# A change to a kernel

A Trainium2 kernel in raw Bass. Each change is traced through the code before it is run; then its result is given, and at the end why.

## The inputs

From the reference program:

~~~python
kernel_name = 'mk_sandwich_d1_jaxref_r4_4ada02'
~~~

The reference program's inputs, by name, type and shape:

~~~text
L0_attn_x: float32 [2, 2048, 256]
L0_attn_g: float32 [1]
L0_attn_uv_w: float32 [1152, 256]
L0_attn_gamma: float32 [2, 128]
L0_attn_beta: float32 [2, 128]
L0_attn_w_rel: float32 [511]
L0_attn_o_w: float32 [256, 512]
L0_attn_res_scale: float32 [256]
L0_ffn_gate_weight: float32 [32, 256]
L0_ffn_e_score_correction_bias: float32 [32]
L0_ffn_experts_gate_up: float32 [32, 256, 256]
L0_ffn_experts_down: float32 [32, 256, 128]
L0_ffn_shared_gate_w: float32 [256, 256]
L0_ffn_shared_up_w: float32 [256, 256]
L0_ffn_shared_down_w: float32 [256, 256]
~~~

## The kernel

This version passes the check below. Parts that the changes do not touch are left out, as marked.

~~~python
from contextlib import ExitStack
import concourse.bass as bass
from concourse import mybir
F32 = mybir.dt.float32
F32R = mybir.dt.float32r
BF16 = mybir.dt.bfloat16
I32, U32 = mybir.dt.int32, mybir.dt.uint32
ALU = mybir.AluOpType
ACT = mybir.ActivationFunctionType
AX_X = mybir.AxisListType.X
P = 128
EPS = 1e-5
EPS_WEIGHT_SUM = 1e-20
ROUTED_SCALE = 2.5
TOP_GROUPS, TOP_EXPERTS = 4, 6
# ... lines 16 to 20 left out
class Steps:
    def __init__(self, engine, sem, base=0, settled=None):
        self.engine, self.sem, self.base, self.n, self.settled = engine, sem, base, 0, settled
    def then(self, instruction):
        instruction.then_inc(self.sem, 1)
        self.n += 1
        self.engine.wait_ge(self.sem, self.base + self.n)
        if self.settled:
            self.settled(self.engine)
def gau_moe_sandwich(nc, x, g, uv_wT, gamma, beta, w_rel, o_wT, res_scale, gate_wT, gate_bias,
                     gate_up_wT, down_wT, rope_cos, rope_sin, identity, earlier,
                     place_of_token, region_start, unit_multiples, unit_numbers, fill_rows, out):
    T, D = x.shape
    L = rope_cos.shape[1]
# ... lines 35 to 37 left out
    I = gate_up_wT.shape[2] // 2
    N_ROUTED = GROUPS * PER_GROUP
    BATCH = T // L
    BLK = 512
    TB = BLK // P
    NBLK = T // BLK
    NBB = L // BLK
    NJ = L // P
    NT = T // P
    DC, EC = D // P, E // P
    SCORE_SCALE = float(S) ** -0.5
    R = L // NBB - 1
    BIASED = [j for j in range(NJ) if j * P - (L - 1) + L - 1 < R - 1]
    BIAS = BLK + (len(BIASED) - 1) * P
# ... lines 52 to 57 stand in the diff
        return bass.AP(ap.tensor, 0, [[0, P], [1, n]])
    with ExitStack() as whole:
        def tensor(stack, name, shape, dtype=F32):
            return stack.enter_context(nc.sbuf_tensor(name, shape, dtype))
        def sem(stack, name):
            return stack.enter_context(nc.semaphore(name))
        waits_settled = sem(whole, "waits_settled")
        def settled(engine):
            engine.sem_inc(waits_settled, 1)
        bank = [whole.enter_context(nc.psum_tensor(f"bank{n}", [P, BLK], F32)) for n in range(8)]
        ident = tensor(whole, "ident", [P, P])
        minus_half = tensor(whole, "minus_half", [P, TB])
        with ExitStack() as attn:
            sb = lambda name, shape, dtype=F32: tensor(attn, name, shape, dtype)
            uv_w = [sb(f"uv_w_{h}", [P, DC, 2 * E + S], F32R) for h in ("hi", "lo")]
            o_w = [sb(f"o_w_{h}", [P, EC, D], F32R) for h in ("hi", "lo")]
# ... lines 74 to 76 left out
            res_all = sb("res_all", [P, D])
# ... lines 78 to 81 left out
            with ExitStack() as st:
                uv_raw = tensor(st, "uv_raw", [P, DC, 2 * E + S])
                o_raw = tensor(st, "o_raw", [P, EC, D])
                w_loaded, small_loaded = sem(st, "w_loaded"), sem(st, "small_loaded")
                w_hi_ready, w_lo_ready = sem(st, "w_hi_ready"), sem(st, "w_lo_ready")
                SMALL = 11
                with nc.Block() as block:
                    @block.sync
                    def _(sp):
                        sp.dma_start(uv_raw[:], uv_wT.rearrange("(c p) n -> p c n", p=P)).then_inc(w_loaded, 16)
                        sp.dma_start(o_raw[:], o_wT.rearrange("(c p) n -> p c n", p=P)).then_inc(w_loaded, 16)
# ... lines 93 to 101 left out
                        for dst, src in small:
                            sp.dma_start(dst, src).then_inc(small_loaded, 16)
                        assert len(small) == SMALL
                    @block.scalar
                    def _(act):
                        act.wait_ge(w_loaded, 32)
# ... lines 108 to 112 left out
                    def _(dve):
                        dve.wait_ge(small_loaded, 16 * SMALL)
# ... lines 115 to 118 left out
                        dve.wait_ge(w_loaded, 32)
# ... lines 120 to 127 left out
            qT = [sb(f"qT_{h}", [P, L], F32R) for h in ("hi", "lo")]
            kT = [sb(f"kT_{h}", [P, L], F32R) for h in ("hi", "lo")]
            u_blk = sb("u_blk", [P, EC, BLK])
            pair = [sb(f"pair_{h}", [P, EC, BLK], F32R) for h in ("hi", "lo")]
            x_in = sb("x_in", [P, TB, D])
            x_res = sb("x_res", [P, TB, D])
            mean1, rstd1 = sb("mean1", [P, NT]), sb("rstd1", [P, NT])
# ... lines 135 to 142 left out
            s_f32 = sb("s_f32", [P, 2, BLK])
            s_hi = [sb(f"s_hi{n}", [P, BLK], F32R) for n in range(2)]
            s_lo = [sb(f"s_lo{n}", [P, BLK], F32R) for n in range(2)]
            post = sb("post", [P, D])
            stats2, mv2, rstd2 = sb("stats2", [P, 6]), sb("mv2", [P, 2]), sb("rstd2", [P, 1])
# ... lines 148 to 154 stand in the diff
            AHEAD = 9
            Z = {n: sem(attn, n) for n in ready + ahead + stored}
            N_GROUPS = 2 * EC + 1
            block = attn.enter_context(nc.Block())
            @block.sync
            def _(sp):
# ... lines 161 to 164 left out
                def load_block(n, a):
                    sp.wait_ge(Z["x_turned"], DC * n + AHEAD)
                    sp.dma_start(x_in[:], blocks(x)[n]).then_inc(Z["x_loaded"], 16)
                    sp.wait_ge(Z["qk_lo_ready"], 2 * n + AHEAD)
                    sp.dma_start(cos_blk[:], rope_cos[:, bass.ds(a * BLK, BLK)]).then_inc(Z["rope_loaded"], 16)
                    sp.dma_start(sin_blk[:], rope_sin[:, bass.ds(a * BLK, BLK)]).then_inc(Z["rope_loaded"], 16)
# ... lines 171 to 173 left out
                def load_residual(I):
                    sp.wait_ge(Z["x1_stored"], 16 * I + 16)
                    sp.dma_start(x_res[:], blocks(x)[I]).then_inc(Z["xres_loaded"], 16)
                def store_x1(I):
                    sp.wait_ge(Z["x1_ready"], TB * (I + 1) + AHEAD)
                    sp.dma_start(blocks(x1_dram)[I], x_res[:]).then_inc(Z["x1_stored"], 16)
                with sp.Fori(0, BATCH) as bt:
                    with sp.Fori(0, NBB) as a:
# ... lines 182 to 194 stand in the diff
                    step = Steps(pool, Z["pool_ln_step"], n * 6, settled)
                    pool.wait_ge(Z["stats_ready"], n + 1)
                    settled(pool)
                    step.then(pool.tensor_scalar(norm_tmp[:, 0, :], mv1[:, :, 1], EPS, None, ALU.add))
                    pool.tensor_tensor(rstd_blk[:], norm_tmp[:, 0, :], minus_half[:], ALU.pow)
                    step.then(pool.tensor_tensor(norm_tmp[:, 1, :], mv1[:, :, 1], half[:], ALU.pow))
                    step.then(pool.tensor_tensor(norm_tmp[:, 0, :], norm_tmp[:, 1, :], rstd_blk[:], ALU.mult))
                    step.then(pool.tensor_scalar(norm_tmp[:, 0, :], norm_tmp[:, 0, :], EPS, None, ALU.max))
                    step.then(pool.tensor_tensor(norm_tmp[:, 1, :], norm_tmp[:, 0, :], minus_one[:], ALU.pow))
                    step.then(pool.tensor_tensor(norm_tmp[:, 0, :], norm_tmp[:, 1, :], rstd_blk[:], ALU.mult))
                    pool.tensor_scalar(norm_scale[:], norm_tmp[:, 0, :], g_all[:, 0:1], None,
                                       ALU.mult).then_inc(Z["norm_ready"], 1)
                def rotate_k(n):
                    step = Steps(pool, Z["pool_k_step"], n * 2)
                    pool.wait_ge(Z["proj_taken"], N_GROUPS * n + TB + 1 + AHEAD)
                    pool.wait_ge(Z["rope_loaded"], 32 * n + 32)
                    settled(pool)
                    pool.tensor_scalar(k_tmp[:, 0, :], base[:, 0, :], gam[:, 1:2], bet[:, 1:2], ALU.mult, ALU.add)
                    step.then(pool.tensor_scalar(k_tmp[:, 1, :], base[:, 1, :], gam[:, 3:4], bet[:, 3:4],
                                                 ALU.mult, ALU.add))
# ... lines 215 to 218 left out
                def post_rstd(I):
                    for t in range(TB):
                        step = Steps(pool, Z["pool_post_step"], I * TB + t)
# ... lines 222 to 224 left out
                        pool.tensor_tensor(rstd2[:], mv2[:, 1:2], minus_half[:, 0:1],
                                           ALU.pow).then_inc(Z["rstd2_ready"], 1)
# ... lines 227 to 235 left out
            def _(pe):
                xT = [h[:, 0:DC, :] for h in pair]
                def project_block(n):
                    pe.wait_ge(Z["xn_ready"], n + 1)
                    for c in range(DC):
# ... lines 241 to 243 left out
                        last.then_inc(Z["x_turned"], 1)
# ... lines 245 to 310 left out
            def _(act):
                def take_projections(n, a):
                    for c in range(DC):
                        act.wait_ge(Z["x_turned"], DC * n + c + 1 + AHEAD)
# ... lines 315 to 372 left out
            def _(dve):
                def block_stats(n):
# ... lines 375 to 381 left out
                    last.then_inc(Z["stats_ready"], 1)
                def normalise_block(n):
# ... lines 384 to 388 left out
                    tiles = bass.ds(n * TB, TB)
                    dve.tensor_copy(mean1[:, tiles], mv1[:, :, 0])
                    dve.tensor_copy(rstd1[:, tiles], rstd_blk[:]).then_inc(Z["ln1_kept"], 1)
                    dve.wait_ge(Z["ln1_kept"], n + 1)
                    settled(dve)
                def split_block(n, a, prefetch):
                    for c in range(DC):
                        dve.wait_ge(Z["xT_hi_ready"], DC * n + c + 1)
                        dve.tensor_tensor(pair[1][:, c, :], bank[6 + c][:], pair[0][:, c, :].bitcast(F32),
                                          ALU.subtract).then_inc(Z["xT_lo_ready"], 1)
                    for t in range(TB):
                        dve.wait_ge(Z["v_hi_ready"], TB * n + t + 1)
                        dve.tensor_tensor(v[1][:, a * TB + t, :], v_f32[:, t % 2, :],
                                          v[0][:, a * TB + t, :].bitcast(F32), ALU.subtract).then_inc(Z["v_lo_ready"], 1)
                    if prefetch:
                        block_stats(n + 1)
                    step = Steps(dve, Z["dve_q_step"], n * 2)
# ... lines 406 to 417 left out
                    dve.tensor_tensor(qT[1][:, cols], q_tmp[:, 0, :], qT[0][:, cols].bitcast(F32),
                                      ALU.subtract).then_inc(Z["qk_lo_ready"], 1)
                    dve.wait_ge(Z["k_hi_ready"], n + 1)
                    dve.tensor_tensor(kT[1][:, cols], k_tmp[:, 0, :], kT[0][:, cols].bitcast(F32),
                                      ALU.subtract).then_inc(Z["qk_lo_ready"], 1)
# ... lines 423 to 430 left out
                def split_scores(I, j):
# ... lines 432 to 434 left out
                    dve.tensor_tensor(s_lo[j % 2][:], s_f32[:, j % 2, :], s_hi[j % 2][:].bitcast(F32),
                                      ALU.subtract).then_inc(Z["s_lo_ready"], 1)
                def post_sum(I, t):
                    step = Steps(dve, Z["dve_post_step"], (I * TB + t) * 4)
# ... lines 439 to 451 left out
                    dve.bn_aggr(mv2[:], stats2[:]).then_inc(Z["stats2_ready"], 1)
                def post_norm(I, t):
                    step = Steps(dve, Z["dve_post_step"], (I * TB + t) * 4 + 3)
# ... lines 455 to 457 left out
                def query_block(I, bt, first, biased):
# ... lines 459 to 469 left out
                    for e in range(EC):
                        dve.tensor_tensor(u_blk[:, e, :], u_blk[:, e, :], bank[e][:], ALU.mult).then_inc(Z["gated"], 1)
                    for e in range(EC):
                        dve.wait_ge(Z["gated_hi"], EC * I + e + 1)
                        dve.tensor_tensor(pair[1][:, e, :], u_blk[:, e, :], pair[0][:, e, :].bitcast(F32),
                                          ALU.subtract).then_inc(Z["gated_lo"], 1)
                with dve.Fori(0, BATCH) as bt:
                    block_stats(bt * NBB)
                    normalise_block(bt * NBB)
                    with dve.Fori(0, NBB - 1) as a:
                        split_block(bt * NBB + a, a, True)
                    split_block(bt * NBB + NBB - 1, NBB - 1, False)
                    query_block(bt * NBB, bt, True, [])
                    with dve.Fori(1, NBB - 1) as ib:
                        query_block(bt * NBB + ib, bt, False, [])
                    query_block(bt * NBB + NBB - 1, bt, False, BIASED)
# ... lines 486 to 501 stand in the diff
        more_units = tensor(whole, "more_units", [P, 1], I32)
        with ExitStack() as route:
            sb = lambda name, shape, dtype=F32: tensor(route, name, shape, dtype)
            gate_w = [sb(f"gate_w_{h}", [P, DC, P], F32R) for h in ("hi", "lo")]
            gate_raw = sb("gate_raw", [P, DC, P])
            sh_raw = sb("sh_raw", [P, 2, DC + 1, 2 * I])
            sh_w = [sb(f"sh_w_{h}", [P, 2, DC + 1, 2 * I], F32R) for h in ("hi", "lo")]
            bias_all = sb("bias_all", [P, N_ROUTED])
            first_place = sb("first_place", [P, NT])
            region_all = sb("region_all", [P, N_ROUTED])
            before = sb("before", [P, P], BF16)
            ones = sb("ones", [P, P], BF16)
# ... lines 514 to 519 stand in the diff
            rstd3, shift3 = sb("rstd3", [P, NT]), sb("shift3", [P, NT])
            scoreT = sb("scoreT", [P, BLK])
            score = sb("score", [P, TQ, N_ROUTED])
            sfc, r1, r2, r3, r4 = [sb(f"route{n}", [P, TQ, N_ROUTED]) for n in range(5)]
            grp = [sb(f"grp{n}", [P, TQ, GROUPS]) for n in range(5)]
            top8 = sb("top8", [P, TQ, 8])
            few = sb("few", [P, 3, TQ])
            weight = sb("weight", [P, TQ, N_ROUTED])
            chosen_bf = sb("chosen_bf", [P, TQ, N_ROUTED], BF16)
            count = sb("count", [P, N_ROUTED])
            count2 = sb("count2", [P, N_ROUTED])
            over = sb("over", [P, N_ROUTED, T // N_UNIT])
# ... lines 532 to 541 stand in the diff
                xT_hi_ready xT_lo_ready logits_ready sigmoid_ready score_turned ranks_ready placed
# ... lines 543 to 562 stand in the diff
                    e = N_ROUTED + h
# ... lines 564 to 589 stand in the diff
                    for t in range(TQ):
                        for c in range(slots_of):
                            pool.indirect_dma_start(rows_dram, bass.IndirectOffsetOnAxis(
                                ap=row_index[k][:, t, c:c + 1], axis=0), token_rows[k][:, t, :], None
                            ).then_inc(F[dma[t % 2]], 16)
                            if c == 2 and t >= 1:
                                landed(q, t - 1)
                    landed(q, TQ - 1)
                def landed(q, t):
                    pool.wait_ge(F[dma[t % 2]], 16 * slots_of * (TQ // 2 * q + t // 2 + 1))
                    pool.sem_inc(F["row_free"], 1)
                with pool.Fori(0, NQ // 2) as h:
# ... lines 602 to 604 left out
            def _(pe):
                def shared_up(h):
                    for part in range(2):
# ... lines 608 to 611 left out
                def token_block(q, k, b):
                    n = q * 2 + b
                    pe.wait_ge(F["xf_ready"], n + 1)
                    for c in range(DC):
                        for t in range(TB):
                            last = pe.transpose(bank[6 + c][:, t * P:(t + 1) * P],
                                                token_rows[k][:, b * TB + t, c * P:(c + 1) * P], ident[:])
                        last.then_inc(F["x_turned"], 1)
                    pe.wait_ge(F["xT_hi_ready"], DC * (n + 1))
                    pe.wait_ge(F["xT_lo_ready"], DC * (n + 1))
                    for c in range(DC):
                        last = product(pe, bank[5][:], [h[:, c, :] for h in gate_w],
                                       [h[:, c, :] for h in xT], c == 0, c == DC - 1)
                    last.then_inc(F["logits_ready"], 1)
                    shared_up(0)
                    pe.wait_ge(F["sigmoid_ready"], n + 1)
                    pe.wait_ge(F["ranks_taken"], q + AHEAD)
                    settled(pe)
                    for t in range(TB):
                        at = (b * TB + t) * N_ROUTED
                        last = pe.transpose(bank[4][:, at:at + N_ROUTED],
                                            scoreT[0:N_ROUTED, t * P:(t + 1) * P], ident[0:N_ROUTED, 0:N_ROUTED])
                    last.then_inc(F["score_turned"], 1)
                    pe.wait_ge(F["product_ready"], 2 * n + 1)
                    shared_up(1)
                    pe.wait_ge(F["act_hi"], 2 * n + 2)
                    pe.wait_ge(F["act_lo"], 2 * n + 2)
                    pe.wait_ge(F["sh_taken"], 2 * n + AHEAD)
                    for t in range(TB):
                        o = bank[2 + t // 2][:, (t % 2) * D:(t % 2 + 1) * D]
                        for h in range(2):
                            last = product(pe, o, [a[:, t * P:(t + 1) * P] for a in act_pair[h]],
                                           [w[:, h, DC, :] for w in sh_w], h == 0, h == 1)
                    last.then_inc(F["sh_ready"], 1)
# ... lines 646 to 656 left out
                pe.wait_ge(F["w_hi"], 1)
                pe.wait_ge(F["w_lo"], 1)
                pe.wait_ge(F["consts"], 1)
# ... lines 660 to 665 left out
            def _(act):
                def normalise(q, k, b):
                    n = q * 2 + b
                    act.wait_ge(F["row_free"], TQ * (q - 1) + AHEAD)
                    for t in range(TB):
                        tile = bass.ds(n * TB + t, 1)
                        last = act.activation(token_rows[k][:, b * TB + t, 0:D], x1[:, n * TB + t, :], ACT.Identity,
                                              bias=shift3[:, tile], scale=rstd3[:, tile])
                    last.then_inc(F["xf_ready"], 1)
                def token_block(q, k, b):
                    n = q * 2 + b
                    normalise(q, k, b)
                    for c in range(DC):
                        act.wait_ge(F["x_turned"], DC * n + c + 1)
                        act.activation(xT[0][:, c, :], bank[6 + c][:], ACT.Copy).then_inc(F["xT_hi_ready"], 1)
                    act.wait_ge(F["logits_ready"], n + 1)
                    act.activation(scoreT[:], bank[5][:], ACT.Sigmoid).then_inc(F["sigmoid_ready"], 1)
                    for h in range(2):
                        act.wait_ge(F["up_ready"], 2 * n + h + 1)
                        act.activation(act_f32[:, h, :], bank[0][:], ACT.Silu).then_inc(F["silu_ready"], 1)
                        act.wait_ge(F["product_ready"], 2 * n + h + 1)
                        act.activation(act_pair[h][0][:], act_f32[:, h, :], ACT.Copy).then_inc(F["act_hi"], 1)
                    act.wait_ge(F["sh_ready"], n + 1)
# ... lines 689 to 716 stand in the diff
                    while d < width:
                        dve.tensor_copy(b[..., 0:d], a[..., 0:d])
                        step.then(dve.tensor_tensor(b[..., d:], a[..., d:], a[..., 0:width - d], ALU.add))
                        a, b, d = b, a, 2 * d
                    return a, b
                def choose(step, value, at, k, width, out_, bufs, counts):
                    above, equal, run, other = bufs
                    at_all = at.to_broadcast([P, TQ, width])
# ... lines 725 to 728 left out
                    step.then(dve.tensor_scalar(counts, counts, -1.0, float(k), ALU.mult, ALU.add))
                    run, other = prefix(step, run, other, width)
                    step.then(dve.tensor_tensor(other, run, counts.unsqueeze(2).to_broadcast([P, TQ, width]),
                                                ALU.is_le))
                    step.then(dve.tensor_tensor(other, other, equal, ALU.mult))
                    step.then(dve.tensor_tensor(out_, other, above, ALU.add))
                def token_block(n):
                    for c in range(DC):
                        dve.wait_ge(F["xT_hi_ready"], DC * n + c + 1)
                        dve.tensor_tensor(xT[1][:, c, :], bank[6 + c][:], xT[0][:, c, :].bitcast(F32),
                                          ALU.subtract).then_inc(F["xT_lo_ready"], 1)
                    for h in range(2):
                        dve.wait_ge(F["silu_ready"], 2 * n + h + 1)
                        dve.tensor_tensor(act_f32[:, h, :], act_f32[:, h, :], bank[1][:],
                                          ALU.mult).then_inc(F["product_ready"], 1)
                        dve.wait_ge(F["act_hi"], 2 * n + h + 1)
# ... lines 745 to 751 stand in the diff
                    dve.tensor_copy(score[:], by_tile).then_inc(F["score_taken"], 1)
                    dve.wait_ge(F["score_taken"], q + 1 + AHEAD)
                    step.then(dve.tensor_tensor(sfc[:], score[:], bias_all[:].unsqueeze(1).to_broadcast([P, TQ, N_ROUTED]),
                                                ALU.add))
                    by_group = lambda ap: ap.rearrange("p t (g k) -> p t g k", k=PER_GROUP)
                    step.then(dve.tensor_reduce(grp[0][:], by_group(sfc[:]), AX_X, ALU.max))
                    settled(dve)
                    for t in range(TQ):
# ... lines 760 to 763 left out
                    keep = grp[0][:].unsqueeze(3).to_broadcast([P, TQ, GROUPS, PER_GROUP])
                    step.then(dve.tensor_tensor(by_group(sfc[:]), by_group(sfc[:]), keep, ALU.mult))
                    settled(dve)
                    for t in range(TQ):
# ... lines 768 to 775 left out
                    dve.wait_ge(F["row_free"], TQ * (q - 1) + AHEAD)
                    settled(dve)
                    dve.tensor_tensor(token_rows[k][:, :, PLACES], nth, first_place[:, bass.ds(q * TQ, TQ)]
                                      .unsqueeze(2).to_broadcast([P, TQ, N_ROUTED]), ALU.add)
                    step.then(dve.tensor_tensor(weight[:], score[:], chosen[:], ALU.mult))
# ... lines 781 to 783 left out
                    step.then(dve.tensor_tensor(weight[:], weight[:],
                                                few[:, 2, :].unsqueeze(2).to_broadcast([P, TQ, N_ROUTED]), ALU.mult))
                    dve.tensor_scalar(token_rows[k][:, :, WEIGHTS], weight[:], ROUTED_SCALE, None, ALU.mult)
                    step.then(dve.tensor_tensor(count2[:], count[:], region_all[:], ALU.add))
                    dve.wait_ge(F["ranks_ready"], q + 1)
                    step.then(dve.tensor_tensor(r1[:], by_tile, count2[:].unsqueeze(1).to_broadcast([P, TQ, N_ROUTED]),
                                                ALU.add))
                    dve.tensor_tensor(count[:], count[:], bank[4][:, TQ * N_ROUTED:(TQ + 1) * N_ROUTED],
                                      ALU.add).then_inc(F["ranks_taken"], 1)
                    step.then(dve.scalar_tensor_tensor(r2[:], r1[:], 1.0, chosen[:], ALU.add, ALU.mult))
                    settled(dve)
                    for t in range(TQ):
                        last = dve.max(top8[:, t, :], r2[:, t, :])
# ... lines 797 to 837 stand in the diff
                even = unit_ids[:, 0:MAX_UNITS:2]
                step.then(dve.tensor_tensor(unit_first[:, 0:MAX_UNITS // 2], even,
                                            a[:, N_ROUTED - 1:N_ROUTED].to_broadcast([P, MAX_UNITS // 2]), ALU.is_lt))
                step.then(dve.tensor_reduce(few[:, 0, 0:1], unit_first[:, 0:MAX_UNITS // 2], AX_X, ALU.add))
                step.then(dve.tensor_scalar(few[:, 0, 0:1], few[:, 0, 0:1], -1.0, None, ALU.add))
                dve.tensor_copy(more_units[:], few[:, 0, 0:1]).then_inc(F["table_ready"], 1)
        with ExitStack() as moe:
            sb = lambda name, shape, dtype=F32: tensor(moe, name, shape, dtype)
            def two(name, shape, dtype=F32):
                return [sb(f"{name}{k}", shape, dtype) for k in range(2)]
# ... lines 848 to 851 left out
            w_down = two_pairs("w_down", [P, D])
            x_rows = two("x_rows", [P, TB, ROW])
# ... lines 854 to 861 left out
            ready = """x_hi x_lo up_hi silu_ready act_hi rows_loaded0 rows_loaded1 w_loaded0
# ... lines 863 to 865 left out
            M = {n: sem(moe, "m_" + n) for n in ready + ahead + scattered}
# ... lines 867 to 877 left out
            def more_pairs(engine):
                return engine.value_load(more_units[0:1, 0:1], min_val=T * slots_of // N_UNIT // 2 - 1,
                                         max_val=MAX_UNITS // 2 - 1)
            @block.sync
            def _(sp):
                for name in ahead:
                    sp.sem_inc(M[name], AHEAD)
                def load_rows(X, k, rows_):
                    sp.wait_ge(M["x_turned"], DC * (X - 1) + AHEAD)
# ... lines 887 to 891 left out
                def load_unit(X, k):
                    row = sp.value_load(unit_table[0:1, 1, bass.ds(X, 1)], min_val=0,
                                        max_val=N_ROUTED * REGION + N_UNIT)
# ... lines 895 to 899 left out
                    sp.dma_start(w_raw[k][:, 0:DC, :], gate_up_wT[bass.ds(expert, 1)].rearrange(
                        "e (c p) n -> p (e c) n", p=P)).then_inc(M[f"w_loaded{k}"], 16)
                    sp.dma_start(w_raw[k][:, DC, :], down_wT[bass.ds(expert, 1)].rearrange("e p n -> p (e n)")
                                 ).then_inc(M[f"w_loaded{k}"], 16)
# ... lines 904 to 935 left out
            def _(pe):
                def turn(X, m, k):
# ... lines 938 to 941 left out
                    for c in range(DC):
# ... lines 943 to 945 left out
                        last.then_inc(M["x_turned"], 1)
# ... lines 947 to 976 left out
            def _(act):
                act.activation(warm[:], ident[:, 0:1], ACT.Silu).then_inc(M["warmed"], 1)
                def take_x(X, m, k):
                    act.wait_ge(M["up_ready"], X - 1 + AHEAD)
                    for c in range(DC):
                        act.wait_ge(M["x_turned"], DC * X + c + 1 + AHEAD)
                        act.activation(uT[k][0][:, c, :], bank[4 + c][:], ACT.Copy).then_inc(M["x_hi"], 1)
                def split_up(X, m, k):
                    act.wait_ge(M[f"w_loaded{k}"], 32 * m + 32)
# ... lines 986 to 1015 left out
            def _(dve):
                def take_x(X, m, k):
                    for c in range(DC):
                        dve.wait_ge(M["x_hi"], DC * X + c + 1)
                        dve.tensor_tensor(uT[k][1][:, c, :], bank[4 + c][:], uT[k][0][:, c, :].bitcast(F32),
                                          ALU.subtract).then_inc(M["x_lo"], 1)
# ... lines 1022 to 1025 left out
                    dve.tensor_copy(meta[k][:], x_rows[k][:, :, bass.ds(expert * 2 + D, 2)]).then_inc(M["x_kept"], 1)
# ... lines 1027 to 1032 left out
                def split_up(X, m, k):
                    dve.wait_ge(M["up_hi"], X + 1)
                    dve.tensor_tensor(w_up[k][1][:], w_raw[k][:, 0:DC, :], w_up[k][0][:].bitcast(F32),
                                      ALU.subtract).then_inc(M["up_lo"], 1)
                def split_down(X, m, k):
                    dve.wait_ge(M["down_hi"], X + 1 + AHEAD)
                    dve.tensor_tensor(w_down[k][1][:], w_raw[k][:, DC, :], w_down[k][0][:].bitcast(F32),
                                      ALU.subtract).then_inc(M["down_lo"], 1)
                def multiply(X, m, k):
                    dve.wait_ge(M["silu_ready"], X + 1)
                    dve.tensor_tensor(unit_act[k][:], unit_act[k][:], bank[2 * k + 1][:],
                                      ALU.mult).then_inc(M["product_ready"], 1)
                def split_act(X, m, k):
                    dve.wait_ge(M["act_hi"], X + 1)
                    dve.tensor_tensor(unit_pair[k][1][:], unit_act[k][:], unit_pair[k][0][:].bitcast(F32),
                                      ALU.subtract).then_inc(M["act_lo"], 1)
                def take_y(X, m, k):
# ... lines 1050 to 1053 left out
                    for t in range(2, TB):
                        dve.tensor_scalar(y_out[k][:, t, :], bank[7][:, (t - 2) * D:(t - 1) * D],
                                          y_weight[k][:, t:t + 1], None, ALU.mult).then_inc(M["dve_y"], 1)
# ... lines 1057 to 1068 left out
        with ExitStack() as fin:
# ... lines 1070 to 1076 left out
            ready = "y_loaded0 y_loaded1 pool_step dve_step stats_ready rstd_ready normed".split()
            ahead = "summed pool_added out_ready".split()
            S4 = {n: sem(fin, "s_" + n) for n in ready + ahead + ["out_stored"]}
# ... lines 1080 to 1084 left out
            def _(sp):
# ... lines 1086 to 1092 left out
                def store(n):
                    sp.wait_ge(S4["out_ready"], n + 1 + AHEAD)
                    settled(sp)
                    sp.dma_start(blocks(out)[n], x1[:, bass.ds(n * TB, TB), :]).then_inc(S4["out_stored"], 16)
# ... lines 1097 to 1104 left out
                sp.wait_ge(S4["out_stored"], 16 * NBLK)
            @block.gpsimd
            def _(pool):
# ... lines 1108 to 1113 left out
                def rstd(n, k):
                    pool.wait_ge(S4["stats_ready"], n + 1)
# ... lines 1116 to 1118 left out
                    pool.tensor_tensor(rstd4[k][:], mv4[k][:, :, 1], minus_half[:], ALU.pow).then_inc(S4["rstd_ready"], 1)
# ... lines 1120 to 1129 left out
            def _(dve):
                SUM_STEPS = 5
                def sum_block(n, m, k):
                    step = Steps(dve, S4["dve_step"], n * SUM_STEPS, settled)
# ... lines 1134 to 1151 left out
                    last.then_inc(S4["stats_ready"], 1)
                def normalise(n, k):
                    dve.wait_ge(S4["rstd_ready"], n + 1)
# ... lines 1155 to 1160 left out
                    tiles = x1[:, bass.ds(n * TB, TB), :]
                    dve.tensor_tensor(tiles, tiles, total[k][:], ALU.add).then_inc(S4["out_ready"], 1)
# ... lines 1163 to 1170 left out
                normalise(NBLK - 1, 1)
def layout(L0_attn_x, L0_attn_g, L0_attn_uv_w, L0_attn_gamma, L0_attn_beta, L0_attn_w_rel, L0_attn_o_w,
           L0_attn_res_scale, L0_ffn_gate_weight, L0_ffn_e_score_correction_bias, L0_ffn_experts_gate_up,
           L0_ffn_experts_down, L0_ffn_shared_gate_w, L0_ffn_shared_up_w, L0_ffn_shared_down_w):
    import numpy as np
    B, L, D = L0_attn_x.shape
    S = L0_attn_gamma.shape[1]
    I = L0_ffn_experts_down.shape[2]
    half = S // 2
    exponent = np.arange(half, dtype=np.float32) / np.float32(half)
    inv_freq = (10000.0 ** exponent.astype(np.float64)).astype(np.float32)
    angle = (np.arange(L, dtype=np.float32)[:, None] * inv_freq).astype(np.float64).T
    cos, sin = np.cos(angle), np.sin(angle)
    gate_up = [L0_ffn_experts_gate_up]
    down = [L0_ffn_experts_down]
    for lo in range(0, L0_ffn_shared_gate_w.shape[0], I):
        gate_up.append(np.concatenate([L0_ffn_shared_gate_w[lo:lo + I], L0_ffn_shared_up_w[lo:lo + I]])[None])
        down.append(L0_ffn_shared_down_w[None, :, lo:lo + I])
    gate = np.zeros((D, 128), np.float32)
# ... lines 1190 to 1197 stand in the diff
        beta=L0_attn_beta.T, w_rel=w_rel, o_wT=L0_attn_o_w.T, res_scale=L0_attn_res_scale,
        gate_wT=gate, gate_bias=L0_ffn_e_score_correction_bias,
        gate_up_wT=np.concatenate(gate_up).transpose(0, 2, 1), down_wT=np.concatenate(down).transpose(0, 2, 1),
# ... lines 1201 to 1207 stand in the diff
def kernel(**inputs):
    import numpy as np
    import concourse.bacc as bacc
    from concourse.bass_utils import run_bass_kernel_spmd
    arrays = layout(**{name: np.asarray(a) for name, a in inputs.items()})
    nc = bacc.Bacc("TRN2", target_bir_lowering=False, num_devices=1)
    args = [nc.dram_tensor(f"in_{name}", a.shape, mybir.dt.from_np(a.dtype), kind="ExternalInput").ap()
            for name, a in arrays.items()]
    out = nc.dram_tensor("out", arrays["x"].shape, F32, kind="ExternalOutput").ap()
    gau_moe_sandwich(nc, *args, out)
    result = run_bass_kernel_spmd(nc, [{f"in_{name}": a for name, a in arrays.items()}], core_ids=[0])
    return result.results[0]["out"].reshape(inputs["L0_attn_x"].shape)
~~~

## The check

Each version is built for the chip and then run in the instruction-level simulator with its race detector on. The run must end, and the outputs must be finite and agree with the reference within bounds. A version can fail by a data race, a semaphore race, a deadlock, NaN or inf, wrong values, a read of memory that it has not written, or a refusal by the build. The simulator fills memory that was never written with NaN and refuses most reads of bytes that still belong to an earlier tile. The race detector takes semaphore waits and drains, with what follows from them, as order. Queue order serves between TensorE's matmuls and transposes, except in the row-tile case below; on another engine it does not order a compute instruction's write after an earlier compute instruction's read, whatever the distance. It also counts as data races, when nothing orders them, two engines on one PSUM bank and 32-partition quadrant, reads included; two matmuls from different row tiles of one tiling mode into one bank and quadrant; and two Pool instructions in which different Q7 cores both read or both write the same 16 partitions, the cores being counted from each operand's start partition. A wait on an engine's compute instruction covers its earlier compute instructions. Most reads of SBUF or PSUM bytes last written under another tensor's name are refused, padding included.

## Change 1, to the kernel above

~~~diff
--- before.py
+++ after.py
@@ -52,6 +52,16 @@
     assert S == P and I == P and EC == 4 and DC == 2 and w_rel.shape[0] == BIAS + P - 1
     x1_dram = nc.dram_tensor("x1_scratch", [T, D], F32, kind="Internal").ap()
     u_dram = nc.dram_tensor("u_scratch", [NBLK, P, EC, BLK], F32, kind="Internal").ap()
+    N_UNIT = 4 * P
+    REGION = T + N_UNIT
+    ROW = D + 2 * N_ROUTED
+    PLACES, WEIGHTS = slice(D, ROW, 2), slice(D + 1, ROW, 2)
+    slots_of = TOP_EXPERTS
+    MAX_UNITS = T * slots_of // N_UNIT + N_ROUTED
+    LIST = MAX_UNITS + 2
+    SPARE = 2
+    rows_dram = nc.dram_tensor("rows_scratch", [N_ROUTED * REGION + SPARE * N_UNIT, ROW], F32, kind="Internal").ap()
+    y_dram = nc.dram_tensor("y_scratch", [T * slots_of + N_UNIT, D], F32, kind="Internal").ap()
     def blocks(ap):
         return ap.rearrange("(b t p) d -> b p t d", t=TB, p=P)
     def broadcast_rows(ap, n):
@@ -148,7 +158,7 @@
             ready = """x_loaded stats_ready norm_ready xn_ready ln1_kept xT_hi_ready xT_lo_ready proj_done
                 v_hi_ready rope_loaded q_hi_ready k_hi_ready u_loaded scores_ready squared
                 gated_hi biased xres_loaded stats2_ready rstd2_ready dve_ln_step pool_ln_step
-                dve_q_step pool_k_step dve_post_step pool_post_step""".split()
+                dve_q_step pool_k_step dve_post_step pool_post_step filled""".split()
             ahead = """x_turned proj_taken v_lo_ready q_ready k_ready qk_lo_ready scores_taken s_hi_ready
                 s_lo_ready pv_done gated gated_lo o_ready o_taken x1_ready""".split()
             stored = "u_stored x1_stored".split()
@@ -182,13 +192,20 @@
                         load_block(bt * NBB + a, a)
                     sp.wait_ge(Z["u_stored"], 16 * (bt * NBB + NBB) + 16)
                     load_u(bt * NBB)
+                    with sp.Fori(0, N_ROUTED // BATCH) as e:
+                        sp.dma_start(rows_dram[bass.ds((bt * (N_ROUTED // BATCH) + e) * REGION, N_UNIT), :],
+                                     fill_rows).then_inc(Z["filled"], 16)
                     with sp.Fori(1, NBB) as ib:
                         load_residual(bt * NBB + ib - 1)
                         load_u(bt * NBB + ib)
                         store_x1(bt * NBB + ib - 1)
                     load_residual(bt * NBB + NBB - 1)
                     store_x1(bt * NBB + NBB - 1)
+                for r in range(SPARE):
+                    at = N_ROUTED * REGION + r * N_UNIT
+                    sp.dma_start(rows_dram[at:at + N_UNIT, :], fill_rows).then_inc(Z["filled"], 16)
                 sp.wait_ge(Z["x1_stored"], 16 * NBLK + 16)
+                sp.wait_ge(Z["filled"], 16 * (N_ROUTED + SPARE))
             @block.gpsimd
             def _(pool):
                 def norm_factors(n):
@@ -486,16 +503,6 @@
                     for t in range(TB):
                         post_sum(bt * NBB + NBB - 1, t)
                         post_norm(bt * NBB + NBB - 1, t)
-        N_UNIT = 4 * P
-        REGION = T + N_UNIT
-        ROW = D + 2 * N_ROUTED
-        PLACES, WEIGHTS = slice(D, ROW, 2), slice(D + 1, ROW, 2)
-        slots_of = TOP_EXPERTS
-        MAX_UNITS = T * slots_of // N_UNIT + N_ROUTED
-        LIST = MAX_UNITS + 2
-        SPARE = 2
-        rows_dram = nc.dram_tensor("rows_scratch", [N_ROUTED * REGION + SPARE * N_UNIT, ROW], F32, kind="Internal").ap()
-        y_dram = nc.dram_tensor("y_scratch", [T * slots_of + N_UNIT, D], F32, kind="Internal").ap()
         x1 = tensor(whole, "x1", [P, NT, D])
         shared = tensor(whole, "shared", [P, NT, D])
         unit_table = tensor(whole, "unit_table", [P, 2, LIST], I32)
@@ -514,6 +521,7 @@
             before_f32 = sb("before_f32", [P, P])
             TQ = 2 * TB
             NQ = NT // TQ
+            PARTS = (slice(0, TQ), slice(TQ, NT))
             token_rows = [sb(f"token_rows{k}", [P, TQ, ROW]) for k in range(2)]
             xT = [sb(f"xT_{h}", [P, DC, BLK], F32R) for h in ("hi", "lo")]
             stats3, mv3 = sb("stats3", [P, NT, 6]), sb("mv3", [P, NT, 2])
@@ -532,10 +540,9 @@
             multiples = sb("multiples", [P, T // N_UNIT])
             unit_ids = sb("unit_ids", [P, LIST])
             unit_expert, unit_first = sb("unit_expert", [P, LIST]), sb("unit_first", [P, LIST])
-            unit_rows = sb("unit_rows", [P, N_ROUTED], I32)
+            step_rows = sb("step_rows", [P, N_ROUTED])
             ended = sb("ended", [P, LIST, N_ROUTED])
             row_index = [sb(f"row_index{k}", [P, TQ, 8], U32) for k in range(2)]
-            fill = sb("fill", [P, TB, ROW])
             act_f32 = sb("act_f32", [P, 2, BLK])
             act_pair = [[sb(f"act_{h}{k}", [P, BLK], F32R) for h in ("hi", "lo")] for k in range(2)]
             ready = """small_loaded w_loaded x1_loaded w_hi w_lo consts stats_ready rstd_ready x_turned xf_ready
@@ -543,20 +550,20 @@
                 up_ready silu_ready product_ready act_hi act_lo sh_ready table_ready dve_step
                 pool_step""".split()
             ahead = "score_taken chosen_ready ranks_taken sh_taken row_free".split()
-            dma = ["scattered0", "scattered1", "filled"]
+            dma = ["scattered0", "scattered1"]
             F = {n: sem(route, "r_" + n) for n in ready + ahead + dma}
             block = route.enter_context(nc.Block())
             @block.sync
             def _(sp):
                 for name in ahead:
                     sp.sem_inc(F[name], AHEAD)
-                with sp.Fori(0, NBLK) as n:
-                    sp.dma_start(x1[:, bass.ds(n * TB, TB), :], blocks(x1_dram)[n]).then_inc(F["x1_loaded"], 16)
+                for n in range(2):
+                    sp.dma_start(x1[:, n * TB:(n + 1) * TB, :], blocks(x1_dram)[n]).then_inc(F["x1_loaded"], 16)
                 small = [(gate_raw[:], gate_wT.rearrange("(c p) n -> p c n", p=P)),
                          (bias_all[:], broadcast_rows(gate_bias, N_ROUTED)),
                          (first_place[:], place_of_token), (region_all[:], broadcast_rows(region_start, N_ROUTED)),
                          (before_f32[:], earlier), (multiples[:], broadcast_rows(unit_multiples, T // N_UNIT)),
-                         (fill[:], fill_rows), (unit_ids[:], broadcast_rows(unit_numbers, LIST))]
+                         (unit_ids[:], broadcast_rows(unit_numbers, LIST))]
                 for dst, src in small:
                     sp.dma_start(dst, src).then_inc(F["small_loaded"], 16)
                 for h in range(2):
@@ -564,26 +571,20 @@
                     sp.dma_start(sh_raw[:, h, 0:DC, :], gate_up_wT[e].rearrange("(c p) n -> p c n", p=P)
                                  ).then_inc(F["w_loaded"], 16)
                     sp.dma_start(sh_raw[:, h, DC, :], down_wT[e]).then_inc(F["w_loaded"], 16)
-                sp.wait_ge(F["table_ready"], 1)
-                settled(sp)
-                with sp.Fori(0, N_ROUTED) as e:
-                    n_e = sp.value_load(unit_rows[0:1, bass.ds(e, 1)], min_val=0, max_val=T)
-                    sp.dma_start(rows_dram[bass.ds(e * REGION + n_e, N_UNIT), :].rearrange("(t p) d -> p t d", p=P),
-                                 fill[:]).then_inc(F["filled"], 16)
-                for r in range(SPARE):
-                    at = N_ROUTED * REGION + r * N_UNIT
-                    sp.dma_start(rows_dram[at:at + N_UNIT, :].rearrange("(t p) d -> p t d", p=P),
-                                 fill[:]).then_inc(F["filled"], 16)
-                sp.wait_ge(F["filled"], 16 * (N_ROUTED + SPARE))
+                for n in range(2, NBLK):
+                    sp.dma_start(x1[:, n * TB:(n + 1) * TB, :], blocks(x1_dram)[n]).then_inc(F["x1_loaded"], 16)
             @block.gpsimd
             def _(pool):
                 step = Steps(pool, F["pool_step"])
-                pool.wait_ge(F["stats_ready"], 1)
-                step.then(pool.tensor_scalar(mv3[:, :, 1], mv3[:, :, 1], EPS, None, ALU.add))
-                step.then(pool.tensor_tensor(rstd3[:], mv3[:, :, 1],
-                                             minus_half[:, 0:1].to_broadcast([P, NT]), ALU.pow))
-                step.then(pool.tensor_tensor(shift3[:], mv3[:, :, 0], rstd3[:], ALU.mult))
-                pool.tensor_scalar(shift3[:], shift3[:], -1.0, None, ALU.mult).then_inc(F["rstd_ready"], 1)
+                for part, tiles in enumerate(PARTS):
+                    pool.wait_ge(F["stats_ready"], part + 1)
+                    step.then(pool.tensor_scalar(mv3[:, tiles, 1], mv3[:, tiles, 1], EPS, None, ALU.add))
+                    n_tiles = tiles.stop - tiles.start
+                    step.then(pool.tensor_tensor(rstd3[:, tiles], mv3[:, tiles, 1],
+                                                 minus_half[:, 0:1].to_broadcast([P, n_tiles]), ALU.pow))
+                    step.then(pool.tensor_tensor(shift3[:, tiles], mv3[:, tiles, 0], rstd3[:, tiles], ALU.mult))
+                    pool.tensor_scalar(shift3[:, tiles], shift3[:, tiles], -1.0, None, ALU.mult
+                                       ).then_inc(F["rstd_ready"], 1)
                 def scatter_quarter(q, k):
                     pool.wait_ge(F["placed"], q + 1)
                     settled(pool)
@@ -689,28 +690,31 @@
                     for b_ in range(2):
                         act.activation(shared[:, bass.ds(n * TB + 2 * b_, 2), :], bank[2 + b_][:],
                                        ACT.Copy).then_inc(F["sh_taken"], 1)
-                act.wait_ge(F["small_loaded"], 16 * 8)
+                act.wait_ge(F["small_loaded"], 16 * 7)
                 act.activation(gate_w[0][:], gate_raw[:], ACT.Copy)
                 act.wait_ge(F["w_loaded"], 64)
                 for h in range(2):
                     last = act.activation(sh_w[0][:, h], sh_raw[:, h], ACT.Copy)
                 last.then_inc(F["w_hi"], 1)
                 act.wait_ge(F["rstd_ready"], 1)
-                with act.Fori(0, NQ // 2) as h:
-                    for k in range(2):
-                        for b in range(2):
-                            token_block(h * 2 + k, k, b)
+                for b in range(2):
+                    token_block(0, 0, b)
+                act.wait_ge(F["rstd_ready"], 2)
+                for q in range(1, NQ):
+                    for b in range(2):
+                        token_block(q, q % 2, b)
             @block.vector
             def _(dve):
-                dve.wait_ge(F["small_loaded"], 16 * 8)
-                dve.memset(count[:], 0.0)
-                dve.memset(ones[:], 1.0)
-                dve.tensor_copy(before[:], before_f32[:]).then_inc(F["consts"], 1)
-                dve.wait_ge(F["w_hi"], 1)
-                dve.tensor_tensor(gate_w[1][:], gate_raw[:], gate_w[0][:].bitcast(F32), ALU.subtract)
-                for h in range(2):
-                    last = dve.tensor_tensor(sh_w[1][:, h], sh_raw[:, h], sh_w[0][:, h].bitcast(F32), ALU.subtract)
-                last.then_inc(F["w_lo"], 1)
+                def split_weights():
+                    dve.wait_ge(F["small_loaded"], 16 * 7)
+                    dve.memset(count[:], 0.0)
+                    dve.memset(ones[:], 1.0)
+                    dve.tensor_copy(before[:], before_f32[:]).then_inc(F["consts"], 1)
+                    dve.wait_ge(F["w_hi"], 1)
+                    dve.tensor_tensor(gate_w[1][:], gate_raw[:], gate_w[0][:].bitcast(F32), ALU.subtract)
+                    for h in range(2):
+                        last = dve.tensor_tensor(sh_w[1][:, h], sh_raw[:, h], sh_w[0][:, h].bitcast(F32), ALU.subtract)
+                    last.then_inc(F["w_lo"], 1)
                 ROUTE_STEPS = 40
                 def prefix(step, a, b, width):
                     d = 1
@@ -745,7 +749,7 @@
                         dve.tensor_tensor(act_pair[h][1][:], act_f32[:, h, :], act_pair[h][0][:].bitcast(F32),
                                           ALU.subtract).then_inc(F["act_lo"], 1)
                 def route_quarter(q, k):
-                    step = Steps(dve, F["dve_step"], 1 + q * ROUTE_STEPS)
+                    step = Steps(dve, F["dve_step"], 2 + q * ROUTE_STEPS)
                     dve.wait_ge(F["score_turned"], 2 * q + 2)
                     settled(dve)
                     by_tile = bank[4][:, 0:TQ * N_ROUTED].rearrange("p (t e) -> p t e", t=TQ)
@@ -797,41 +801,50 @@
                     step.then(last)
                     dve.tensor_scalar(row_index[k][:], top8[:], -1.0, None, ALU.add).then_inc(F["placed"], 1)
                     assert step.n == ROUTE_STEPS, step.n
-                for n in range(NBLK):
-                    dve.wait_ge(F["x1_loaded"], 16 * (n + 1))
-                    for t in range(TB):
-                        last = dve.bn_stats(stats3[:, n * TB + t, :], x1[:, n * TB + t, :])
-                last.then_inc(F["dve_step"], 1)
-                dve.wait_ge(F["dve_step"], 1)
-                for t in range(NT):
-                    last = dve.bn_aggr(mv3[:, t, :], stats3[:, t, :])
-                last.then_inc(F["stats_ready"], 1)
+                for part, tiles in enumerate(PARTS):
+                    for t in range(tiles.start, tiles.stop):
+                        if t % TB == 0:
+                            dve.wait_ge(F["x1_loaded"], 16 * (t // TB + 1))
+                        last = dve.bn_stats(stats3[:, t, :], x1[:, t, :])
+                    last.then_inc(F["dve_step"], 1)
+                    dve.wait_ge(F["dve_step"], part + 1)
+                    for t in range(tiles.start, tiles.stop):
+                        last = dve.bn_aggr(mv3[:, t, :], stats3[:, t, :])
+                    last.then_inc(F["stats_ready"], 1)
+                    if part == 0:
+                        split_weights()
                 with dve.Fori(0, NQ // 2) as h:
                     for k in range(2):
                         q = h * 2 + k
                         for b in range(2):
                             token_block(q * 2 + b)
                         route_quarter(q, k)
-                step = Steps(dve, F["dve_step"], 1 + NQ * ROUTE_STEPS)
+                step = Steps(dve, F["dve_step"], 2 + NQ * ROUTE_STEPS)
                 dve.wait_ge(F["ranks_taken"], NQ + AHEAD)
                 wide = [P, N_ROUTED, T // N_UNIT]
                 step.then(dve.tensor_tensor(over[:], count[:].unsqueeze(2).to_broadcast(wide),
                                             multiples[:].unsqueeze(1).to_broadcast(wide), ALU.is_gt))
                 step.then(dve.tensor_reduce(count2[:], over[:], AX_X, ALU.add))
                 a, b = r1[:, 0, :], r2[:, 0, :]
-                dve.tensor_copy(unit_rows[:], count[:])
                 step.then(dve.tensor_copy(a, count2[:]))
                 a, b = prefix(step, a, b, N_ROUTED)
                 wide = [P, LIST, N_ROUTED]
                 step.then(dve.tensor_tensor(ended[:], unit_ids[:].unsqueeze(2).to_broadcast(wide),
                                             a.unsqueeze(1).to_broadcast(wide), ALU.is_ge))
                 step.then(dve.tensor_reduce(unit_expert[:], ended[:], AX_X, ALU.add))
-                step.then(dve.tensor_tensor(ended[:], ended[:], count2[:].unsqueeze(1).to_broadcast(wide), ALU.mult))
+                step.then(dve.tensor_scalar(step_rows[:], count2[:], float(N_UNIT), float(REGION), ALU.mult, ALU.add))
+                step.then(dve.tensor_tensor(step_rows[:], step_rows[:], count[:], ALU.subtract))
+                last_e = N_ROUTED - 1
+                step.then(dve.tensor_tensor(step_rows[:, 0:last_e], step_rows[:, 0:last_e], count[:, 1:N_ROUTED],
+                                            ALU.add))
+                step.then(dve.tensor_scalar(step_rows[:, last_e:N_ROUTED], step_rows[:, last_e:N_ROUTED],
+                                            float(N_UNIT), None, ALU.add))
+                step.then(dve.tensor_tensor(ended[:], ended[:], step_rows[:].unsqueeze(1).to_broadcast(wide), ALU.mult))
                 step.then(dve.tensor_reduce(unit_first[:], ended[:], AX_X, ALU.add))
-                step.then(dve.tensor_tensor(unit_first[:], unit_ids[:], unit_first[:], ALU.subtract))
-                step.then(dve.tensor_scalar(unit_first[:], unit_first[:], float(N_UNIT), None, ALU.mult))
-                step.then(dve.scalar_tensor_tensor(unit_first[:], unit_expert[:], float(REGION), unit_first[:],
+                step.then(dve.tensor_scalar(unit_first[:], unit_first[:], count[:, 0:1], None, ALU.add))
+                step.then(dve.scalar_tensor_tensor(unit_first[:], unit_ids[:], -float(N_UNIT), unit_first[:],
                                                    ALU.mult, ALU.add))
+                step.then(dve.tensor_scalar(unit_first[:], unit_first[:], 0.0, None, ALU.max))
                 dve.tensor_copy(unit_table[:, 1, :], unit_first[:])
                 step.then(dve.tensor_scalar(unit_expert[:], unit_expert[:], N_ROUTED - 1.0, None, ALU.min))
                 dve.tensor_copy(unit_table[:, 0, :], unit_expert[:])
@@ -1190,8 +1203,8 @@
     gate[:, :L0_ffn_gate_weight.shape[0]] = L0_ffn_gate_weight.T
     token = np.arange(B * L).reshape(-1, 128).T
     place_of_token = (token * 6 - 1).astype(np.float32)
-    fill_rows = np.zeros((128, 4, D + 64), np.float32)
-    fill_rows[:, :, D::2] = B * L * 6 + np.arange(512).reshape(4, 128).T[:, :, None]
+    fill_rows = np.zeros((512, D + 64), np.float32)
+    fill_rows[:, D::2] = B * L * 6 + np.arange(512)[:, None]
     w_rel = np.pad(L0_attn_w_rel, (0, 512), mode="edge")
     arrays = dict(
         x=L0_attn_x.reshape(B * L, D), g=L0_attn_g, uv_wT=L0_attn_uv_w.T, gamma=L0_attn_gamma.T,
@@ -1201,7 +1214,7 @@
         rope_cos=np.concatenate([cos, cos]).astype(np.float32),
         rope_sin=np.concatenate([-sin, sin]).astype(np.float32), identity=np.eye(128, dtype=np.float32),
         earlier=np.triu(np.ones((128, 128), np.float32), 1),
-        place_of_token=place_of_token, region_start=np.arange(32, dtype=np.float32) * (B * L + 512),
+        place_of_token=place_of_token, region_start=np.arange(32, dtype=np.float32) * (B * L + 512) + 512,
         unit_multiples=np.arange(B * L // 512, dtype=np.float32) * 512,
         unit_numbers=np.arange(B * L * 6 // 512 + 34, dtype=np.float32), fill_rows=fill_rows)
     return {name: np.ascontiguousarray(a) for name, a in arrays.items()}
~~~

### Trace

**Step 1. The hunks in order.**
- Size constants, `rows_dram` and `y_dram` move to the top of the function.
- `filled` joins the attention semaphores `Z`.
- SP in attention issues DRAM-to-DRAM fills of `rows_dram`, 512 rows at each region start, plus 2 spare blocks, then waits for `16 * (N_ROUTED + SPARE)`.
- The routing block gains `PARTS` and `step_rows`, and loses `fill`, `unit_rows` and its own `filled`.
- SP loads `x1` blocks 0 and 1, then 7 small tensors, the weights, and the remaining blocks. Its table wait and fills go.
- Pool computes `rstd3`/`shift3` in two parts. ACT unrolls its quarters and waits `rstd_ready` at 1, then at 2.
- DVE computes statistics in two parts with `split_weights` between them; the `dve_step` base becomes 2.
- The unit table arithmetic is rewritten. `fill_rows` becomes 2-D, and `region_start` gains 512.

**Step 2. Fill count and shapes.** `ROW = D + 2 * N_ROUTED` and `fill_rows` has D + 64 columns, so N_ROUTED = 32, as `np.arange(32)` agrees. With DC = 2, D is 256 and ROW is 320. Source and destination are both [512, 320]. The indices `bt * (32 // BATCH) + e` cover 0 to 31 once when BATCH divides 32. `BATCH = T // L` is 2 for the input [2, 2048, 256]; the count is 32 + 2 = 34 DMAs, and the wait is 544. Only that final wait uses `filled`, so no partial count can satisfy an earlier one. The fills wait for nothing, so they cannot close a cycle in the SP stream. SDMA engines can take DRAM on both sides, and an SP DMA without cast is legal. At 1280 bytes a row, 512 rows stay far below 65,535 descriptors per engine.

**Step 3. Do fills and scatters overlap?** Fills write [eR, eR+512), with R = T + 512. `region_start` is eR + 512, so `count2` places token ranks at eR+512 up to eR+511+n_e. As n_e ≤ T, the last is below (e+1)R. They are disjoint, and the fills are also complete before SP leaves the attention block.

**Step 4. Table formula.** Let c_j be the units of expert j, n_j its count, and C_e the sum of the c_j before e. `step_rows` for j < 31 is 512c_j + R − n_j + n_{j+1}. Summed over the ended experts plus `count[:, 0:1]`, the n terms telescope to 512C_e + eR + n_e. The `scalar_tensor_tensor` adds −512i. Start = eR + n_e − 512(i − C_e).
- First unit of e: rows eR+n_e to eR+n_e+511, exactly the last 512 rows of the token range or fill below it.
- Last unit: eR + n_e − 512(c_e − 1). Since n_e > 512(c_e − 1), this is at least eR + 1.
- Example n_e = 700, c_e = 2: starts at eR+700 and eR+188. Together they cover eR+188 to eR+1211, and tokens occupy eR+512 to eR+1211. Every token occurs once, and the other rows are fill.
- An expert with n = 0 contributes R + n_{j+1} and no unit; the sum still telescopes.

**Step 5. Past the last unit.** The last expert adds 512c + R − n + 512, so the total is 512C + 32R + 512 − 512i. For i = C this gives 32R + 512, for i = C+1 it gives 32R. Both are filled spare blocks, and the larger equals `max_val=N_ROUTED * REGION + N_UNIT`. Would i = C+2 land in unwritten rows 32R−512 onward? In the earlier formula that entry was 32R + 1024, above `max_val` and past the tensor, so the unchanged loops cannot have loaded it. `more_units` depends on `a`, which is unchanged. All sums are integers well below 2^24 at any plausible T, so fp32 is exact.

**Step 6. Fill rows in `y_dram`.** Row r names place 6T + r, r = 0..511, inside `T * slots_of + N_UNIT`. A unit takes a contiguous part of fill rows, so places in one scatter remain distinct. Units of different experts shared such dummy places before too; the scatter waits are untouched.

**Step 7. DVE table hazards.** Each new in-place operation is wrapped in `step.then`, which waits for completion. `count` was last written under `ranks_taken`, and `dve.wait_ge(F["ranks_taken"], NQ + AHEAD)` covers it. `step_rows` is fully written by its first `tensor_scalar` before it is read. The pointer scalar is fp32 [P, 1], legal.

**Step 8. `x1` loads and statistics.** TQ = 8 tiles, so part 0 covers blocks 0 and 1. At t = 0 the wait is 16, at t = 4 it is 32, at t = 8 it is 48, and the final value is 16·NBLK. Several DMAs in flight share `x1_loaded`. The Trainium skill, on DMA semaphores, warns that partial completions of a later DMA can fill the count. Is that a new fault? The increments and thresholds are the same as before, all on one SP queue. The waits keep their form, with one difference: seven small and four weight loads, on other semaphores, stand between blocks 1 and 2. These separate the `x1` transfers further; still, the hazard is not closed by a wait.

**Step 9. Step semaphores.** `dve_step` gets 1 from part 0 and 2 from part 1, so the base of `2 + q * ROUTE_STEPS` matches; the first routed step waits for 3. The final base is 2 + 40·NQ. Pool's counter runs 1 to 6 with base 0.

**Step 10. Cross-engine order in two parts.** Pool touches `mv3` tiles 0–7 after `stats_ready` 1 while DVE writes tiles from 8 on: disjoint bytes. Pool's last write of part 0 and its part 1 work are disjoint in `shift3`. ACT reads tiles 0–7 after `rstd_ready` 1 and tiles from 8 on after 2. Completion of `shift3` implies the earlier `rstd3` was waited for. `x1` reaches ACT through DVE and Pool.

**Step 11. Deadlock through `split_weights`?** DVE waits for `w_hi`; ACT gives it after small and weight loads only. SP has no wait beyond its prologue. ACT then waits for `rstd_ready` 1, given by Pool after part 0, which precedes `split_weights`. The chain ends. The memset of `count` precedes the part 1 `dve_step` wait, which covers it. PE still waits for `w_hi`, `w_lo` and `consts`.

**Step 12. Counts and removed waits.** `small` has `gate_raw`, `bias_all`, `first_place`, `region_all`, `before_f32`, `multiples`, `unit_ids`: 7, matching `16 * 7`. SP no longer waits for `table_ready`, yet reads `unit_table` in the next block. PE, ACT or other users of `more_units` had no such wait before and relied on the block boundary; SP now relies on it as well. The boundary's mechanism is not printed.

**Step 13. ACT unroll.** Buffers q % 2 repeat the old k. For q = 0 the `row_free` threshold is −8 + 9 = 1, met by the 9 initial increments; q = 1 needs 9, q = 2 needs 17. `bass.ds` with integers already occurs in `normalise(NBLK - 1, 1)`. Space falls by 5120 bytes per partition with `fill` gone.

**Step 14. Weighing.** No certain fault was found. The riskiest new access is a unit's load that starts below its tokens, in the fill rows; `sp.wait_ge(Z["filled"], 16 * (N_ROUTED + SPARE))` and the bound start ≥ eR + 1 close it. Lesser risks are the block boundary for `unit_table` and the shared `x1_loaded`. The forecast is a pass.

Verdict before the run: it passes the check (chance of passing: 85 in 100).

### Result

The version failed with a semaphore race.

~~~text
SemaphoreRace: DVE (I-4121) waits for semaphore $151 r_x1_loaded >= 16, which can be met by SP (I-3059) (incremented it to 16) and also by SP (I-3060) (incremented it to 32): on hardware the wait may pass after either.
~~~

## Trying a fix

Step 8 named it: I-4121 is likely DVE's t = 0 wait for 16 on `x1_loaded`; I-3059 and I-3060 are the newly unrolled loads of blocks 0 and 1. Each part needs its own semaphore and full count; waiting for 32 alone would still admit later loads.

~~~diff
--- before.py
+++ after.py
@@ -551,5 +551,5 @@
                 pool_step""".split()
             ahead = "score_taken chosen_ready ranks_taken sh_taken row_free".split()
-            dma = ["scattered0", "scattered1"]
+            dma = ["scattered0", "scattered1", "x1_rest"]
             F = {n: sem(route, "r_" + n) for n in ready + ahead + dma}
             block = route.enter_context(nc.Block())
@@ -573,5 +573,5 @@
                     sp.dma_start(sh_raw[:, h, DC, :], down_wT[e]).then_inc(F["w_loaded"], 16)
                 for n in range(2, NBLK):
-                    sp.dma_start(x1[:, n * TB:(n + 1) * TB, :], blocks(x1_dram)[n]).then_inc(F["x1_loaded"], 16)
+                    sp.dma_start(x1[:, n * TB:(n + 1) * TB, :], blocks(x1_dram)[n]).then_inc(F["x1_rest"], 16)
             @block.gpsimd
             def _(pool):
@@ -803,7 +803,6 @@
                     assert step.n == ROUTE_STEPS, step.n
                 for part, tiles in enumerate(PARTS):
+                    dve.wait_ge(F[("x1_loaded", "x1_rest")[part]], 16 * ((tiles.stop - tiles.start) // TB))
                     for t in range(tiles.start, tiles.stop):
-                        if t % TB == 0:
-                            dve.wait_ge(F["x1_loaded"], 16 * (t // TB + 1))
                         last = dve.bn_stats(stats3[:, t, :], x1[:, t, :])
                     last.then_inc(F["dve_step"], 1)
~~~

Part 0 waits for 32, the whole of `x1_loaded`; part 1 waits for 16 * (NBLK - 2), the whole of `x1_rest`. No increment is left over to meet either wait early. The routing block gets back the one semaphore that it lost with `filled`. No wait cycle arises, because SP's loads wait for nothing from DVE. The removed `table_ready` wait, resting on the block boundary, remains the main risk. Chance of passing: 82 in 100.

The patched version passed the check.

The run confirms that the two waits for totals end the reported race and that no second fault shows, including at the block boundary where the forecast saw the main risk; the patched version was not run on a chip. It cures the fault. It gives up the statistics of a block while later blocks of its part load. "Each part needs its own semaphore" is too strong: one per block would do and keep that overlap, and one semaphore could serve both parts if SP waited for 32 on it before issuing the later loads.

## Why change 1 failed

A wait on a semaphore shared by DMAs in flight together, none of them ordered after another or after the wait or already known complete to the waiting engine, is sound only at the total of all of them; the Trainium skill's page on DMA asks for one semaphore per in-flight slot. Before the change DVE awaited the whole of `small_loaded`, whose loads SP issued behind all the `x1` loads, before its waits on `x1_loaded`. After the change `bn_stats` could read stale bytes on a chip.

The trace in hindsight. Step 8 met the exact hazard, cited the page's warning, then set it aside: "The increments and thresholds are the same as before, all on one SP queue." That took the passing run as proof of the thresholds, and its "with one difference" overlooked what the diff prints: DVE's wait for `small_loaded`, which had stood ahead of the statistics, went into `split_weights`, behind part 0. Being on one SP queue does not keep the single increments of DMAs spread over several engines apart: on a shared semaphore a later load's early engines can help to fill the count of 16 before the first load has landed.

Step 14 then ranked the shared `x1_loaded` among "Lesser risks", although step 8 had said that the hazard "is not closed by a wait". Step 10's "`x1` reaches ACT through DVE and Pool" rests on the same unsound waits for tiles 0–7: `stats_ready` 1 followed a wait for 32, which later loads could help to meet, where the earlier kernel first waited for the total. In the patched version that wait is a total again, so the chain holds.

Step 2 applied the right test to `filled`, where only the final total is awaited, but its reasoning was not carried to `x1_loaded`. The unit table arithmetic in steps 4 and 5 holds on recount.

To carry over. When DMAs in flight share a semaphore, check that every wait counts each DMA that is not already known complete to the waiting engine and is ordered neither after the wait nor after the DMAs that it counts, since such a DMA can help to meet a lower threshold. When a change moves or removes a wait that stood ahead of such waits, or moves such DMAs in their queue, redo this check even if the thresholds stay the same.
